# A change to a kernel

A Trainium2 kernel in raw Bass. Each change is traced through the code before it is run; then its result is given, and at the end why.

## The inputs

From the reference program:

~~~python
kernel_name = 'mk_decoder_preln_d1_seqx_r4_b667c4'
~~~

The reference program's inputs, by name, type and shape:

~~~text
x: float32 [4, 512, 256]
ctx_1024: float32 [4, 1601, 256]
L0_attn_Wz_f: float32 [256, 256]
L0_attn_bz_f: float32 [256]
L0_attn_Wh_f: float32 [256, 256]
L0_attn_bh_f: float32 [256]
L0_attn_Wz_b: float32 [256, 256]
L0_attn_bz_b: float32 [256]
L0_attn_Wh_b: float32 [256, 256]
L0_attn_bh_b: float32 [256]
L0_attn_W_out: float32 [512, 256]
L0_attn_b_out: float32 [256]
L0_xattn_Wq: float32 [256, 256]
L0_xattn_Wk: float32 [256, 256]
L0_xattn_Wv: float32 [256, 256]
L0_ffn_Wq: float32 [256, 512]
L0_ffn_bq: float32 [512]
L0_ffn_bn_gamma: float32 [64]
L0_ffn_bn_beta: float32 [64]
L0_ffn_sub_key0: float32 [32, 32]
L0_ffn_sub_key1: float32 [32, 32]
L0_ffn_expert_down: float32 [256, 256]
L0_ffn_expert_up: float32 [256, 256]
~~~

## The kernel

This version passes the check below. Parts that the changes do not touch are left out, as marked.

~~~python
import concourse.bass as bass
from concourse import mybir
from contextlib import ExitStack
F32 = mybir.dt.float32
F32R = mybir.dt.float32r
ALU = mybir.AluOpType
ACT = mybir.ActivationFunctionType
AX = mybir.AxisListType
P = 128
BATCH, SEQ, D = 4, 512, 256
TOKENS = BATCH * SEQ
TPB = SEQ // P
TILES = TOKENS // P
DC = D // P
CTX = 1601
CT = -(-CTX // P)
CLAST = CTX - (CT - 1) * P
CPAD = CTX + CTX % 2
PIECES = DC * -(-CTX // SEQ) + (CT - 1) // 2 + 1
# ... lines 20 to 22 left out
HEADS, QD = 8, 64
HALF = QD // 2
KEYS, TOPK, EXPERTS = 32, 4, 256
QC = HEADS * QD // P
ATT_SCALE = float(D) ** -0.5
class Stage:
# ... lines 29 to 34 left out
    def sem(self, name):
        return self.ctx.enter_context(self.nc.semaphore(f"{self.name}_{name}"))
def context_pieces(d, keep, b):
# ... lines 38 to 40 left out
    for k in range(DC):
        for a in range(0, CTX, SEQ):
            e = min(a + SEQ, CTX)
# ... lines 44 to 58 left out
def rstd_head(dve, link, var, ve):
    link(dve.tensor_scalar(ve, var, LN_EPS, None, ALU.add))
def rstd_tail(dve, link, ve, root, y, t, u, rstd):
    link(dve.reciprocal(y, root))
    link(dve.tensor_tensor(t, y, y, ALU.mult))
    link(dve.scalar_tensor_tensor(out=u, in0=t, scalar=-0.5, in1=ve, op0=ALU.mult, op1=ALU.mult))
    return dve.scalar_tensor_tensor(out=rstd, in0=u, scalar=1.5, in1=y, op0=ALU.add, op1=ALU.mult)
def stage_gru(nc, keep, d):
# ... lines 67 to 69 left out
    with ExitStack() as ctx:
        st = Stage(nc, ctx, "gru")
# ... lines 72 to 77 left out
        bias = st.sb("bias", [P, 4, DC])
# ... lines 79 to 85 left out
        xTh = st.sb("xTh", [P, 2, DC, SEQ], F32R)
        xTl = st.sb("xTl", [P, 2, DC, SEQ], F32R)
        z, c, sg, r, g = (st.sb(n, [P, 2, SEQ]) for n in ("z", "c", "sg", "r", "g"))
        hT = st.sb("hT", [P, 2, 2 * DC, SEQ])
        pT = st.ps("pT", [P, DC, SEQ])
        pP = st.ps("pP", [P, 4, SEQ])
# ... lines 92 to 94 left out
        ld_x = [st.sem(f"ld_x{b}") for b in range(BATCH)]
        ld_w, ld_wa, ld_small, ld_wout, ld_ctx = (st.sem(n) for n in ("ld_w", "ld_wa", "ld_small", "ld_wout", "ld_ctx"))
        dve_chain, ident_set, ident_ready = st.sem("dve_chain"), st.sem("ident_set"), st.sem("ident_ready")
        ve_ready, root_ready, nbias_ready = st.sem("ve_ready"), st.sem("root_ready"), st.sem("nbias_ready")
        wh_ready, wl_ready = st.sem("wh_ready"), st.sem("wl_ready")
        prep_mm, prep_hi, prep_lo = st.sem("prep_mm"), st.sem("prep_hi"), st.sem("prep_lo")
        xn_ready, xT_mm, xTh_ready, xTl_ready = (st.sem(n) for n in ("xn_ready", "xT_mm", "xTh_ready", "xTl_ready"))
        proj_mm, gates, relu_ready, g_ready, zg_ready, h_ready = (
            st.sem(n) for n in ("proj_mm", "gates", "relu_ready", "g_ready", "zg_ready", "h_ready"))
        ve2_ready, x0_mm, x0_high, x0_low, q0_mm, q0_high = (
            st.sem(n) for n in ("ve2_ready", "x0_mm", "x0_high", "x0_low", "q0_mm", "q0_high"))
        xb_ready, out_mm, x2_ready = st.sem("xb_ready"), st.sem("out_mm"), st.sem("x2_ready")
        ld_piece = [st.sem(f"ld_piece{n}") for n in range(RAW)]
        piece_hi, piece_lo, pad_set = st.sem("piece_hi"), st.sem("piece_lo"), st.sem("pad_set")
# ... lines 109 to 114 left out
        with nc.Block() as block:
# ... lines 116 to 126 left out
            def _(pool):
# ... lines 128 to 138 left out
                for b in range(BATCH):
                    for u in range(UNITS):
# ... lines 141 to 147 left out
                        pool.tensor_tensor(z[:, u % 2], z[:, u % 2], g[:, u % 2], ALU.mult).then_inc(zg_ready, 1)
                        if u == 1:
                            pool.wait_ge(xn_ready, b + 1)
                            xb = x_all[:, b * TPB:(b + 1) * TPB, :]
                            pool.tensor_tensor(xb, xb, bout[:].unsqueeze(1).broadcast_to([P, TPB, D]),
                                               ALU.add).then_inc(xb_ready, 1)
            @block.scalar
            def _(act):
                for m, n in enumerate(("Wz_f", "Wh_f", "Wz_b", "Wh_b")):
                    act.dma_start(w[:, m], d[n].rearrange("(k p) n -> p k n", p=P)).then_inc(ld_w, 16)
                act.dma_start(bias[:], d["gate_bias"]).then_inc(ld_small, 16)
# ... lines 159 to 183 left out
                for b in range(BATCH):
                    for u in range(UNITS):
# ... lines 186 to 194 left out
                        act.activation(z[:, u % 2], zp, ACT.Sigmoid,
                                       bias=bias[:, 2 * way, ch:ch + 1]).then_inc(gates, 1)
                        act.activation(c[:, u % 2], zp, ACT.Sigmoid, scale=-1.0,
                                       bias=nbias[:, 2 * way, ch:ch + 1]).then_inc(gates, 1)
# ... lines 199 to 201 left out
                        act.activation(sg[:, u % 2], pP[:, (2 * n + 1) % 4], ACT.Sigmoid,
                                       bias=bias[:, 2 * way + 1, ch:ch + 1]).then_inc(gates, 1)
# ... lines 204 to 214 left out
            def _(dve):
# ... lines 216 to 227 left out
                def normalise(b):
                    if b >= 2:
                        dve.wait_ge(xT_mm, b - 1)
                    for t in range(TPB):
                        i = b * TPB + t
                        last = dve.tensor_scalar(xn[:, b % 2, t], x_all[:, i], mv1[:, i, 0:1], rstd[:, i:i + 1],
                                                 ALU.subtract, ALU.mult)
# ... lines 235 to 244 left out
                for n, (a, e) in enumerate(groups):
# ... lines 246 to 248 left out
                    dve.tensor_scalar(ve[:, a:e], mv1[:, a:e, 1], LN_EPS, None, ALU.add).then_inc(ve_ready, 1)
# ... lines 250 to 256 left out
                dve.tensor_scalar(nbias[:], bias[:], -1.0, None, ALU.mult).then_inc(nbias_ready, 1)
# ... lines 258 to 262 left out
                def scan(b, u):
# ... lines 264 to 268 left out
                    keepg, add = c[:, u % 2], z[:, u % 2]
                    if u >= DC:
                        keepg, add = c[:, u % 2, ::-1], z[:, u % 2, ::-1]
                    dve.tensor_tensor_scan(hT[:, b % 2, u], keepg, add, 0.0, ALU.mult, ALU.add).then_inc(h_ready, 1)
                def residual(b):
                    dve.wait_ge(xb_ready, b + 1)
                    xb = x_all[:, b * TPB:(b + 1) * TPB, :]
                    if b < BATCH - 1:
                        for n in range(2):
                            dve.wait_ge(out_mm, TPB * b + 2 * (n + 1))
                            last = dve.tensor_tensor(xb[:, 2 * n:2 * n + 2], pO[:, n], xb[:, 2 * n:2 * n + 2], ALU.add)
                    else:
                        for t in range(TPB):
                            dve.wait_ge(out_mm, TPB * b + t + 1)
                            last = dve.tensor_tensor(xb[:, t], last_bank(t), xb[:, t], ALU.add)
# ... lines 284 to 287 left out
                for b in range(BATCH):
                    for u in range(UNITS):
# ... lines 290 to 292 left out
                        dve.tensor_scalar(r[:, u % 2], hp, bias[:, 2 * way + 1, ch:ch + 1], 0.0,
                                          ALU.add, ALU.max).then_inc(relu_ready, 1)
# ... lines 295 to 297 left out
                        dve.scalar_tensor_tensor(out=g[:, u % 2], in0=sg[:, u % 2], scalar=0.5, in1=r[:, u % 2],
                                                 op0=ALU.min, op1=ALU.add).then_inc(g_ready, 1)
# ... lines 300 to 305 left out
                        if u == 0 and b >= 2:
                            residual(b - 2)
                            if b == 2:
                                dve.tensor_scalar(ve[:, 0:TPB], mv2[:, 0:TPB, 1], LN_EPS, None, ALU.add)\
# ... lines 310 to 317 left out
                for t in range(TPB):
                    last = dve.tensor_scalar(xn[:, 0, t], x_all[:, t], mv2[:, t, 0:1], rstd[:, t:t + 1],
                                             ALU.subtract, ALU.mult)
# ... lines 321 to 402 left out
def stage_attention(nc, keep, d):
# ... lines 404 to 407 left out
    KB = -(-CPAD // SEQ)
    RING = 3
    GROUPS = [range(i, min(i + 4, CT)) for i in range(0, CT, 4)]
    NG = len(GROUPS)
# ... lines 412 to 435 left out
    with ExitStack() as ctx:
        st = Stage(nc, ctx, "att")
        ve, root, y0, t0, u0, rstd = (st.sb(n, [P, TILES]) for n in ("ve", "root", "y0", "t0", "u0", "rstd"))
        xn = st.sb("xn", [P, TPB, D])
        qT1 = [st.sb(n, [P, DC, SEQ], F32R) for n in ("qT1h", "qT1l")]
        qT = (qT0, qT1)
# ... lines 442 to 451 left out
        pS = st.ps("pS", [P, KB * SEQ])
        pA = st.ps("pA", [P, SEQ])
        pR = st.ps("pR", [P, RING, SEQ])
        dve_chain, root_ready, ve_ready, xn_ready = (st.sem(n) for n in ("dve_chain", "root_ready", "ve_ready", "xn_ready"))
        ld_piece = [st.sem(f"ld_piece{n}") for n in range(RAW)]
        piece_hi, piece_lo, pad_set = st.sem("piece_hi"), st.sem("piece_lo"), st.sem("pad_set")
        bank_full, bank_high, bank_free = st.sem("bank_full"), st.sem("bank_high"), st.sem("bank_free")
        score_mm, max_ready, exp_ready, rinv_ready = (st.sem(n) for n in ("score_mm", "max_ready", "exp_ready", "rinv_ready"))
        value_mm, val_ready, x3_ready = st.sem("value_mm"), st.sem("val_ready"), st.sem("x3_ready")
# ... lines 461 to 469 left out
        def half(it, which, n):
# ... lines 471 to 474 left out
            if kind == "Q":
                return qT[a % 2][which][:, i], bank
            if kind == "P":
                rows = CLAST if GROUPS[i][-1] == CT - 1 else P
                m = len(GROUPS[i])
                return pT[which][0:rows, GROUPS[i][0]:GROUPS[i][0] + m], \
                    bank[0:rows, 0:m * P].rearrange("p (t n) -> p t n", n=P)
            return vT[which][:, a % 2], bank[:, 0:DC * P].rearrange("p (t n) -> p t n", n=P)
        def wait_overwrite(eng, it):
            kind, a, i = it
            if kind == "X" and a >= 2:
                eng.wait_ge(bank_full, place[("Q", a - 1, DC - 1)] + 1)
            elif kind == "Q" and a >= 2:
                eng.wait_ge(score_mm, KB * TPB * (a - 1))
            elif kind == "P" and a >= 1:
                eng.wait_ge(value_mm, NG * (a - 1) + i + 1)
            elif kind == "V" and a >= 2:
                eng.wait_ge(bank_full, place[("O", a - 2, 0)] + 1)
        with nc.Block() as block:
# ... lines 494 to 512 left out
            def _(act):
# ... lines 514 to 521 left out
                def values(g):
# ... lines 523 to 526 left out
                    act.activation(val[:, g % 2], pA[:, 0:D], ACT.Copy, scale=rinv[:, g % 2:g % 2 + 1])\
                        .then_inc(val_ready, 1)
                for g in range(TILES + 2):
                    if 0 <= g - 2 < TILES:
                        values(g - 2)
                    for it in SLOTS[g]:
                        if it[0] == "E":
# ... lines 534 to 537 left out
                            act.activation(prob[:, g % 2], pS[:, 0:CTX], ACT.Exp, bias=nmax[:, g % 2:g % 2 + 1],
                                           scale=ATT_SCALE, accum_out=rowsum[:, g % 2:g % 2 + 1]).then_inc(exp_ready, 1)
                        elif it[0] not in "AO":
# ... lines 541 to 553 left out
            def _(dve):
# ... lines 555 to 562 left out
                def normalise(b):
                    if b >= 2:
                        dve.wait_ge(bank_full, place[("X", b - 1, DC - 1)] + 1)
                    for t in range(TPB):
                        i = (b % BATCH) * TPB + t
                        mv = mv2 if b < BATCH else mv3
                        last = dve.tensor_scalar(xn[:, t], x_all[:, i], mv[:, i, 0:1], rstd[:, i:i + 1],
                                                 ALU.subtract, ALU.mult)
# ... lines 571 to 577 left out
                def output(g):
                    n = place[("O", g, 0)]
                    dve.wait_ge(bank_full, n + 1)
                    dve.tensor_tensor(x_all[:, g], pR[:, n % RING, 0:D], x_all[:, g], ALU.add).then_inc(bank_free, 1)
# ... lines 582 to 584 left out
                def row_max(g):
                    h = g % 2
                    for j in range(KB):
                        dve.wait_ge(score_mm, KB * g + j + 1)
                        last = dve.tensor_reduce(mx[:, h, j:j + 1], pS[:, j * SEQ:min((j + 1) * SEQ, CTX)], AX.X, ALU.max)
                    link(last)
                    link(dve.tensor_reduce(tmax[:, h:h + 1], mx[:, h], AX.X, ALU.max))
                    dve.tensor_scalar(nmax[:, h:h + 1], tmax[:, h:h + 1], -ATT_SCALE, None, ALU.mult).then_inc(max_ready, 1)
# ... lines 593 to 598 left out
                dve.tensor_scalar(ve[:, TPB:], mv2[:, TPB:, 1], LN_EPS, None, ALU.add).then_inc(ve_ready, 1)
                for g in range(TILES + 2):
# ... lines 601 to 608 left out
                    for it in SLOTS[g]:
                        if it[0] == "O":
                            output(it[1])
                        elif it[0] not in "AE":
# ... lines 613 to 618 left out
                    if g == TPB + 1:
                        dve.wait_ge(x3_ready, TPB)
                        dve.tensor_scalar(ve[:, 0:TPB], mv3[:, 0:TPB, 1], LN_EPS, None, ALU.add).then_inc(ve_ready, 1)
# ... lines 622 to 626 left out
            def _(pe):
                def scores(g):
                    b, t = g // TPB, g % TPB
                    if b >= 1:
                        pe.wait_ge(bank_free, place[("Q", b, DC - 1)] + 1)
                    if b >= 1 and t == 0:
                        pe.wait_ge(piece_lo, PIECES * b)
                        pe.wait_ge(pad_set, 2)
                    if g >= 1:
                        pe.wait_ge(exp_ready, g)
                    for j in range(KB):
                        a, e = j * SEQ, min((j + 1) * SEQ, CPAD)
                        split_products(pe, pS[:, a:e], [
                            (tuple(q[:, k, t * P:(t + 1) * P] for q in qT[b % 2]),
                             (cTh[b % 2][:, k, a:e], cTl[b % 2][:, k, a:e])) for k in range(DC)]).then_inc(score_mm, 1)
                def item(it):
                    kind, a, i = it
                    if kind == "A":
# ... lines 645 to 647 left out
                        for kt in GROUPS[i]:
# ... lines 649 to 664 left out
                    elif kind == "Q":
# ... lines 666 to 669 left out
                    elif kind == "P":
                        pe.wait_ge(exp_ready, a + 1)
                        for m, kt in enumerate(GROUPS[i]):
# ... lines 673 to 675 left out
                    elif kind == "V":
# ... lines 677 to 684 left out
                for g in range(TILES + 2):
                    if g < TILES:
                        scores(g)
# ... lines 688 to 690 left out
def stage_ffn(nc, keep, d):
    x_all, ident, mv3 = keep["x"], keep["ident"], keep["mv3"]
    wqh, wql = keep["wqh"], keep["wql"]
    PER = 2
    GROUPS = TILES // PER
    HALVES = 2 * HEADS
# ... lines 697 to 699 left out
    COLS = PER * P
    WEIGH, SUM = 5, 3
    PB = 3
    QS = BATCH * QC
    ES = BATCH * DC
    with ExitStack() as ctx:
        st = Stage(nc, ctx, "ffn")
# ... lines 707 to 709 left out
        bq = st.sb("bq", [P, QC])
# ... lines 711 to 718 left out
        xTs = [keep["xT0"]] + [[st.sb(f"xT{b}{n}", [P, DC, SEQ], F32R) for n in "hl"] for b in range(1, BATCH)]
        qT = st.sb("qT", [P, QC, TOKENS])
        gT = st.sb("gT", [P, DC, TOKENS])
        stats = st.sb("stats", [P, QS, 6])
        mv, avg = st.sb("mv", [P, 2]), st.sb("avg", [P, 2])
        nmean, diff, bve, broot, by, bt, bu, brstd = (
            st.sb(n, [P, 1]) for n in ("nmean", "diff", "bve", "broot", "by", "bt", "bu", "brstd"))
        bn = st.sb("bn", [P, 2])
        sq = st.sb("sq", [P, QC, COLS])
        n2, nroot, ny, nt, nu, ninv = (st.sb(n, [P, 2, PER * HALVES]) for n in ("n2", "nroot", "ny", "nt", "nu", "ninv"))
        s = st.sb("s", [P, 2, PER, HALVES, ROW])
        picked = st.sb("picked", [P, PER, HALVES, ROW])
        top = st.sb("top", [P, 2, PER, HALVES, 2 * TOPK])
        e = st.sb("e", [P, 2, PER, HALVES, KEYS])
        etop = st.sb("etop", [P, 2, PER, HALVES, TOPK])
        total = st.sb("total", [P, PER, HEADS, 2])
        inv = st.sb("inv", [P, PER, HEADS, 2])
        both = st.sb("both", [P, PER * HEADS])
        raw1 = st.sb("raw1", [P, PER * HEADS, FIRSTS])
        sum1, rest, restn = (st.sb(n, [P, PER, HEADS]) for n in ("sum1", "rest", "restn"))
        first = st.sb("first", [P, 2, PER, HEADS, FIRSTS])
        second = st.sb("second", [P, 2, PER, HEADS, KEYS])
        clamped = st.sb("clamped", [P, 2, PER])
# ... lines 742 to 744 left out
        pT = pW = st.ps("pT", [P, DC, SEQ])
        pO = st.ps("pO", [P, 2, SEQ])
        pS = st.ps("pS", [P, 2, SEQ])
        pK = pN = st.ps("pK", [P, SEQ])
        pB = st.ps("pB", [P, SEQ])
        def query_bank(n):
            return pO[:, n % 4] if n % 4 < 2 else pS[:, n % 4 - 2]
        def expert_bank(m):
            return pO[:, m % 4] if m % 4 < 2 else pT[:, m % 4 - 2]
        ld_down, ld_small, ld_key, ld_up = st.sem("ld_down"), st.sem("ld_small"), st.sem("ld_key"), st.sem("ld_up")
        zeroed, pair_ready, const_ready, dve_chain = (st.sem(n) for n in ("zeroed", "pair_ready", "const_ready", "dve_chain"))
        ve_ready, root_ready, down_high, down_low = (st.sem(n) for n in ("ve_ready", "root_ready", "down_high", "down_low"))
        keyn_ready, key_mm, key_ready = st.sem("keyn_ready"), st.sem("key_mm"), st.sem("key_ready")
        xn_ready, xT_mm, xTh_ready, xTl_ready = (st.sem(n) for n in ("xn_ready", "xT_mm", "xTh_ready", "xTl_ready"))
        query_mm, query_read, expert_mm, gelu_ready = (
            st.sem(n) for n in ("query_mm", "query_read", "expert_mm", "gelu_ready"))
        mv_ready, avg_mm, bn_ready = st.sem("mv_ready"), st.sem("avg_mm"), st.sem("bn_ready")
        sq_ready, q_ready, norm_mm, n2_ready, nroot_ready = (
            st.sem(n) for n in ("sq_ready", "q_ready", "norm_mm", "n2_ready", "nroot_ready"))
        score_mm, s_ready, top_ready, e_ready, etop_ready = (
            st.sem(n) for n in ("score_mm", "s_ready", "top_ready", "e_ready", "etop_ready"))
        weights_ready, prod_ready, prod_done, weight_mm, h_ready, out_mm = (
            st.sem(n) for n in ("weights_ready", "prod_ready", "prod_done", "weight_mm", "h_ready", "out_mm"))
# ... lines 768 to 773 stand in the diff
            n, t = i // PER, i % PER
            shape = [P, b - a, FIRSTS, KEYS]
            return eng.tensor_tensor(prod[:, i % PB, a:b].rearrange("p h (i j) -> p h i j", j=KEYS),
                                     first[:, n % 2, t, a:b].unsqueeze(3).broadcast_to(shape),
                                     second[:, n % 2, t, a:b].unsqueeze(2).broadcast_to(shape), ALU.mult)
        with nc.Block() as block:
            @block.sync
            def _(sp):
                sp.dma_start(bq[:], d["fbq"]).then_inc(ld_small, 16)
                sp.dma_start(affine[:], d["bn"]).then_inc(ld_small, 16)
                sp.dma_start(down[:], d["downT"].rearrange("(k p) n -> p k n", p=P)).then_inc(ld_down, 16)
                sp.wait_ge(zeroed, 1)
                for h in range(2):
                    for half in range(2):
                        q = (2 * h + half) * HALF
# ... lines 789 to 795 left out
            @block.gpsimd
            def _(pool):
                pool.memset(key[:], 0.0).then_inc(zeroed, 1)
                pool.memset(pair[:], 0.0).then_inc(pair_ready, 1)
                pool.memset(group_of[:], 0.0).then_inc(const_ready, 1)
                for n, off in enumerate((0, QD, -QD)):
                    pool.wait_ge(pair_ready, n + 1)
                    pool.affine_select(out=pair[:], in_=pair[:], compare_op=ALU.not_equal, fill=0.5, base=off,
                                       pattern=[[-1, P]], channel_multiplier=1).then_inc(pair_ready, 1)
                pool.wait_ge(const_ready, 1)
                pool.wait_ge(pair_ready, 4)
                for q in range(4):
# ... lines 808 to 813 stand in the diff
                for i in range(TILES):
                    n, t = i // PER, i % PER
                    if t == 0:
                        for j in range(max(i - ADD, 0), i - ADD + PER):
                            add_output(j)
                    pool.wait_ge(weights_ready, n + 1)
                    if i >= PB:
                        pool.wait_ge(weight_mm, i - PB + 1)
                    if i < LASTS:
                        outer(pool, i, 0, HEADS // 2).then_inc(prod_ready, 1)
                        pool.wait_ge(prod_ready, i + 1)
                        last = prod[:, i % PB, 0, EXPERTS - 1:EXPERTS]
                        pool.tensor_tensor(last, last, clamped[:, n % 2, t:t + 1], ALU.add).then_inc(prod_done, 1)
# ... lines 827 to 832 left out
            def _(act):
# ... lines 834 to 841 left out
                for b in range(BATCH):
                    for j in range(QC):
                        n = b * QC + j
                        act.wait_ge(query_mm, n + 1)
                        act.activation(qT[:, j, b * SEQ:(b + 1) * SEQ], query_bank(n), ACT.Identity,
                                       bias=bq[:, j:j + 1]).then_inc(query_read, 1)
                        if j == 1 and b + 1 < BATCH:
                            high(b + 1)
                    if b == 0:
                        act.wait_ge(ve_ready, 2)
                        act.activation(kroot[:], k2[:], ACT.Sqrt).then_inc(root_ready, 1)
                        act.wait_ge(ld_down, 16)
                        act.activation(dnh[:], down[:], ACT.Copy).then_inc(down_high, 1)
                act.wait_ge(ve_ready, 3)
                act.activation(broot[:], bve[:], ACT.Sqrt).then_inc(root_ready, 1)
                def normed(n):
                    for c in range(QC):
                        q = qT[:, c, n * COLS:(n + 1) * COLS]
                        act.activation(q, q, ACT.Identity, scale=bn[:, 0:1], bias=bn[:, 1:2]).then_inc(q_ready, 1)
                def squared(n):
                    if n >= 1:
                        act.wait_ge(norm_mm, n)
                    for c in range(QC):
                        act.wait_ge(q_ready, QC * n + c + 1)
                        last = act.activation(sq[:, c], qT[:, c, n * COLS:(n + 1) * COLS], ACT.Square)
                    last.then_inc(sq_ready, 1)
                def norm_root(n):
                    act.wait_ge(n2_ready, n + 1)
                    act.activation(nroot[:, n % 2], n2[:, n % 2], ACT.Sqrt).then_inc(nroot_ready, 1)
                def exponentials(i):
                    n, t = i // PER, i % PER
                    act.wait_ge(s_ready, i + 1)
                    if n >= 2:
                        act.wait_ge(weights_ready, n - 1)
                    act.activation(e[:, n % 2, t], s[:, n % 2, t, :, 0:KEYS], ACT.Exp).then_inc(e_ready, 1)
                def read_output(i):
                    act.wait_ge(out_mm, i + 1)
# ... lines 879 to 895 stand in the diff
                        if i - WEIGH - 1 >= 0:
# ... lines 897 to 904 stand in the diff
            def _(dve):
                chained = [0]
                def note(ins):
                    ins.then_inc(dve_chain, 1)
                    chained[0] += 1
                    return chained[0]
                def need(count):
                    dve.wait_ge(dve_chain, count)
                def link(ins):
                    need(note(ins))
                def normalise(b):
                    if b >= 3:
                        dve.wait_ge(xT_mm, b - 2)
                    for t in range(TPB):
                        i = b * TPB + t
                        last = dve.tensor_scalar(xn[:, b % 2, t], x_all[:, i], mv3[:, i, 0:1], rstd[:, i:i + 1],
                                                 ALU.subtract, ALU.mult)
# ... lines 922 to 927 left out
                dve.tensor_scalar(ve[:, TPB:], mv3[:, TPB:, 1], LN_EPS, None, ALU.add).then_inc(ve_ready, 1)
# ... lines 929 to 932 left out
                link(dve.tensor_tensor(keysq[:], key[:], key[:], ALU.mult))
                link(dve.tensor_reduce(ku[:], keysq[:], AX.X, ALU.add))
                dve.tensor_scalar(k2[:], ku[:], NORM_EPS ** 2, None, ALU.max).then_inc(ve_ready, 1)
                for b in range(BATCH):
                    for j in range(QC):
                        n = b * QC + j
                        dve.wait_ge(query_read, n + 1)
                        last = dve.bn_stats(stats[:, n], qT[:, j, b * SEQ:(b + 1) * SEQ])
# ... lines 941 to 944 left out
                    if b == 0:
# ... lines 946 to 948 left out
                        dve.tensor_scalar(keyn[:], key[:], kinv[:], None, ALU.mult).then_inc(keyn_ready, 1)
# ... lines 950 to 955 left out
                dve.bn_aggr(mv[:], stats[:]).then_inc(mv_ready, 1)
                dve.wait_ge(avg_mm, 1)
                dve.tensor_scalar(avg[:, 1:2], pB[:, 1:2], BN_EPS, None, ALU.add)
                dve.tensor_scalar(nmean[:], pB[:, 0:1], -1.0, None, ALU.mult)
                link(dve.tensor_tensor(diff[:], mv[:, 0:1], pB[:, 0:1], ALU.subtract))
                dve.tensor_scalar(bve[:], diff[:], diff[:], avg[:, 1:2], ALU.mult, ALU.add).then_inc(ve_ready, 1)
                dve.wait_ge(ve_ready, 3)
                dve.wait_ge(root_ready, 3)
                link(rstd_tail(dve, link, bve[:], broot[:], by[:], bt[:], bu[:], brstd[:]))
                link(dve.tensor_tensor(bn[:, 0:1], affine[:, 0:1], brstd[:], ALU.mult))
                dve.tensor_scalar(bn[:, 1:2], bn[:, 0:1], nmean[:], affine[:, 1:2], ALU.mult, ALU.add).then_inc(bn_ready, 1)
                dve.wait_ge(bn_ready, 1)
                def normed(n):
                    for c in range(QC):
                        q = qT[:, c, n * COLS:(n + 1) * COLS]
                        dve.tensor_scalar(q, q, bn[:, 0:1], bn[:, 1:2], ALU.mult, ALU.add).then_inc(q_ready, 1)
                def squares(n):
                    dve.wait_ge(norm_mm, n + 1)
                    dve.tensor_scalar(n2[:, n % 2], pN[:, 0:PER * HALVES], NORM_EPS ** 2, None, ALU.max)\
                        .then_inc(n2_ready, 1)
                def inverse_norm_steps(n):
                    h = n % 2
                    yy, t, u = ny[:, h], nt[:, h], nu[:, h]
                    dve.wait_ge(nroot_ready, n + 1)
                    a = note(dve.reciprocal(yy, nroot[:, h]))
                    yield
                    need(a)
                    a = note(dve.tensor_tensor(t, yy, yy, ALU.mult))
                    yield
                    need(a)
                    a = note(dve.scalar_tensor_tensor(out=u, in0=t, scalar=-0.5, in1=n2[:, h], op0=ALU.mult,
                                                      op1=ALU.mult))
                    yield
                    need(a)
# ... lines 990 to 996 stand in the diff
                    need(norms_at[n])
                    if n >= 2:
                        dve.wait_ge(e_ready, PER * (n - 1))
                    scale = ninv[:, h, t * HALVES:(t + 1) * HALVES].unsqueeze(2).broadcast_to([P, HALVES, KEYS])
                    dve.tensor_tensor(s[:, h, t, :, 0:KEYS], pS[:, i % 2].rearrange("p (g k) -> p g k", k=KEYS),
                                      scale, ALU.mult).then_inc(s_ready, 1)
                    between()
                    dve.wait_ge(s_ready, i + 1)
                    if n >= 2:
                        dve.wait_ge(etop_ready, n - 1)
                    for g in range(HALVES):
                        last = dve.max(top[:, h, t, g], s[:, h, t, g])
                    last.then_inc(top_ready, 1)
                    dve.wait_ge(top_ready, i + 1)
# ... lines 1011 to 1017 stand in the diff
                    ex = e[:, h].rearrange("p t (h s) k -> p (t h) s k", s=2)
                    dve.wait_ge(etop_ready, n + 1)
                    sums = note(dve.tensor_reduce(total[:].rearrange("p t h s -> p (t h s)"),
                                                  etop[:, h].rearrange("p t g k -> p (t g) k"), AX.X, ALU.add))
                    dve.wait_ge(e_ready, PER * (n + 1))
                    need(picked_at[PER * n + PER - 1])
                    own = note(dve.scalar_tensor_tensor(out=raw1[:], in0=mark[:, :, 0, 0:FIRSTS], scalar=ABOVE / 2,
                                                        in1=ex[:, :, 0, 0:FIRSTS], op0=ALU.is_gt, op1=ALU.mult))
                    need(sums)
                    inverse = note(dve.reciprocal(inv[:], total[:]))
                    if n >= 2:
                        dve.wait_ge(prod_done, 2 * PER * (n - 1))
                    dve.scalar_tensor_tensor(out=second[:, h].rearrange("p t h k -> p (t h) k"),
                                             in0=mark[:, :, 1, 0:KEYS], scalar=ABOVE / 2, in1=ex[:, :, 1],
                                             op0=ALU.is_gt, op1=ALU.mult)
                    need(own)
                    owned = note(dve.tensor_reduce(sum1[:].rearrange("p t h -> p (t h)"), raw1[:], AX.X, ALU.add))
                    need(inverse)
                    product = note(dve.tensor_tensor(both[:].rearrange("p (t h) -> p t h", t=PER), inv[:, :, :, 0],
                                                     inv[:, :, :, 1], ALU.mult))
# ... lines 1038 to 1042 left out
                    left = note(dve.tensor_tensor(restn[:], rest[:], inv[:, :, :, 0], ALU.mult))
                    next(norm_step)
                    need(left)
                    dve.tensor_reduce(clamped[:, h], restn[:], AX.X, ALU.add)
                    need(product)
                    dve.tensor_tensor(first[:, h].rearrange("p t h i -> p (t h) i"), raw1[:],
                                      both[:].unsqueeze(2).broadcast_to([P, PER * HEADS, FIRSTS]),
                                      ALU.mult).then_inc(weights_ready, 1)
                    next(norm_step)
                def shared_products(i):
                    n, t = i // PER, i % PER
                    dve.wait_ge(weights_ready, n + 1)
                    dve.wait_ge(weight_mm, i - PB + 1)
                    a = note(outer(dve, i, 0, 1))
                    outer(dve, i, 1, SHARE)
                    last = prod[:, i % PB, 0, EXPERTS - 1:EXPERTS]
                    need(a)
                    dve.tensor_tensor(last, last, clamped[:, n % 2, t:t + 1], ALU.add).then_inc(prod_done, 1)
                def weigh(i):
                    dve.wait_ge(weight_mm, i + 1)
                    if i >= 2:
                        dve.wait_ge(out_mm, i - 1)
                    dve.tensor_tensor(hT[:, i % 2], pW[:, i % 2, 0:DC * P].rearrange("p (c n) -> p c n", n=P),
                                      gT[:, :, i * P:(i + 1) * P], ALU.mult).then_inc(h_ready, 1)
                def output(i):
                    dve.wait_ge(out_mm, i + 1)
                    dve.wait_ge(y_ready, i)
                    dve.tensor_tensor(x_all[:, i], pO[:, i % 2, 0:D], x_all[:, i], ALU.add).then_inc(y_ready, 1)
                norms_at, picked_at = [], []
                normed(0)
                normed(1)
# ... lines 1074 to 1094 stand in the diff
                def transposes(b):
                    pe.wait_ge(xn_ready, b)
                    if b >= 2:
                        pe.wait_ge(xTl_ready, b - 1)
                    for k in range(DC):
                        for t in range(TPB):
                            last = pe.transpose(pT[:, k, t * P:(t + 1) * P], xn[:, b % 2, t, k * P:(k + 1) * P],
                                                ident[:])
                    last.then_inc(xT_mm, 1)
                def expert_product(m):
                    b, c = m // DC, m % DC
                    if m < 2:
                        pe.wait_ge(query_read, QS - 3 + m)
                    elif m < 4:
                        pe.wait_ge(xTl_ready, BATCH - 1)
                    else:
                        pe.wait_ge(gelu_ready, m - 3)
                    split_products(pe, expert_bank(m), [
                        ((dnh[:, k, c * P:(c + 1) * P], dnl[:, k, c * P:(c + 1) * P]), (xTs[b][0][:, k], xTs[b][1][:, k]))
                        for k in range(DC)]).then_inc(expert_mm, 1)
                def norms(n):
                    pe.wait_ge(sq_ready, n + 1)
                    if n >= 1:
                        pe.wait_ge(n2_ready, n)
                    for t in range(PER):
                        for c in range(QC):
                            a = t * HALVES + 4 * c
                            last = pe.matmul(pN[:, a:a + 4], sq[:, c, t * P:(t + 1) * P], group_of[:], start=True, stop=True)
                    last.then_inc(norm_mm, 1)
                def scores(i):
                    pe.wait_ge(q_ready, QC * (i // PER + 1))
                    if i >= 2:
                        pe.wait_ge(s_ready, i - 1)
                    for c in range(QC):
                        last = pe.matmul(pS[:, i % 2, c * P:(c + 1) * P], qT[:, c, i * P:(i + 1) * P], keyT[:],
                                         start=True, stop=True)
                    last.then_inc(score_mm, 1)
                def sum_heads(i):
                    if i >= 2:
                        pe.wait_ge(h_ready, i - 1)
                    pe.wait_ge(prod_done, 2 * (i + 1))
                    for c in range(DC):
                        for h in range(HEADS):
                            last = pe.matmul(pW[:, i % 2, c * P:(c + 1) * P], prod[:, i % PB, h, c * P:(c + 1) * P],
                                             ident[:], start=(h == 0), stop=(h == HEADS - 1))
                    last.then_inc(weight_mm, 1)
                def mix(i):
                    pe.wait_ge(h_ready, i + 1)
                    if i >= 2:
                        if i - 2 < POOL_ADDS:
                            pe.wait_ge(out_read, i - 1)
                        else:
                            pe.wait_ge(y_ready, i - 1)
                    for c in range(DC):
                        last = pe.matmul(pO[:, i % 2, 0:D], hT[:, i % 2, c], up[:, c], start=(c == 0), stop=(c == DC - 1))
                    last.then_inc(out_mm, 1)
                for b in range(BATCH):
                    if b >= 1:
                        pe.wait_ge(xTl_ready, b)
                    for j in range(QC):
                        n = b * QC + j
# ... lines 1156 to 1165 left out
                pe.wait_ge(down_low, 1)
                expert_product(0)
                pe.wait_ge(pair_ready, 4)
                pe.wait_ge(mv_ready, 1)
                pe.matmul(pB[:, 0:2], pair[:], mv[:], start=True, stop=True).then_inc(avg_mm, 1)
                for m in range(1, 3):
                    expert_product(m)
                pe.wait_ge(const_ready, 6)
                pe.wait_ge(key_ready, 1)
                pe.wait_ge(query_read, QS)
                scores(0)
                norms(0)
# ... lines 1178 to 1197 stand in the diff
        keep = {"x": st.sb("x", [P, TILES, D]), "ident": st.sb("ident", [P, P]), "mv2": st.sb("mv2", [P, TILES, 2]),
                "mv3": st.sb("mv3", [P, TILES, 2])}
        for n in ("Mh", "Ml", "WvTh", "WvTl"):
            keep[n] = st.sb(n, [P, DC, D], F32R)
        for n in ("wqh", "wql"):
            keep[n] = st.sb(n, [P, DC, QC * P], F32R)
        keep["xT0"] = [st.sb(n, [P, DC, SEQ], F32R) for n in ("xT0h", "xT0l")]
        with ExitStack() as inner:
            att = Stage(nc, inner, "context")
            keep["raw"] = att.sb("raw", [P, RAW, SEQ])
            keep["qT0"] = [att.sb(n, [P, DC, SEQ], F32R) for n in ("qT0h", "qT0l")]
            def halves(i):
# ... lines 1210 to 1232 left out
def layout(np, i):
    def by_feature(v):
        return v.reshape(-1, P).T
    a = {"x": i["x"], "ctx": i["ctx_1024"], "ctxT": i["ctx_1024"].transpose(0, 2, 1),
# ... lines 1237 to 1241 left out
         "bn": np.stack([np.concatenate([i["L0_ffn_bn_gamma"]] * 2), np.concatenate([i["L0_ffn_bn_beta"]] * 2)], 1),
# ... lines 1243 to 1246 left out
def kernel(**inputs):
# ... lines 1248 to 1254 left out
    d["out"] = nc.dram_tensor("out", (BATCH, SEQ, D), F32, kind="ExternalOutput").ap()
# ... lines 1256 to 1258 left out
~~~

## The check

Each version is built for the chip and then run in the instruction-level simulator with its race detector on. The run must end, and the outputs must be finite and agree with the reference within bounds. A version can fail by a data race, a semaphore race, a deadlock, NaN or inf, wrong values, a read of memory that it has not written, or a refusal by the build. The simulator fills memory that was never written with NaN and refuses most reads of bytes that still belong to an earlier tile.

## Change 1, to the kernel above

~~~diff
--- before.py
+++ after.py
@@ -768,6 +768,8 @@
         out_read, y_ready, stored = st.sem("out_read"), st.sem("y_ready"), st.sem("stored")
         ADD = WEIGH + 2
         POOL_ADDS = TILES - WEIGH
+        FIRST_ACT = 4
+        LAG = TILES - WEIGH + 1
         LASTS = TILES - PER
         SHARE = 5
         def outer(eng, i, a, b):
@@ -808,6 +810,11 @@
                     pool.memset(group_of[q * HALF:(q + 1) * HALF, q:q + 1], 1.0).then_inc(const_ready, 1)
                 pool.wait_ge(const_ready, 5)
                 pool.memset(s[:, :, :, :, KEYS:ROW], ABOVE).then_inc(const_ready, 1)
+                pool.wait_ge(bn_ready, 1)
+                for n in range(2, FIRST_ACT):
+                    for c in range(QC):
+                        q = qT[:, c, n * COLS:(n + 1) * COLS]
+                        pool.tensor_scalar(q, q, bn[:, 0:1], bn[:, 1:2], ALU.mult, ALU.add).then_inc(q_ready, 1)
                 def add_output(i):
                     pool.wait_ge(out_read, i + 1)
                     pool.tensor_tensor(x_all[:, i], y[:, i % 2], x_all[:, i], ALU.add).then_inc(y_ready, 1)
@@ -879,17 +886,16 @@
                     if i >= 2:
                         act.wait_ge(y_ready, i - 1)
                     act.activation(y[:, i % 2], pO[:, i % 2, 0:D], ACT.Copy).then_inc(out_read, 1)
-                squared(0)
-                norm_root(0)
-                squared(1)
-                for m in range(ES):
-                    b, c = m // DC, m % DC
-                    act.wait_ge(expert_mm, m + 1)
-                    act.activation(gT[:, c, b * SEQ:(b + 1) * SEQ], expert_bank(m), ACT.Gelu).then_inc(gelu_ready, 1)
+                for n in range(2):
+                    squared(n)
+                    norm_root(n)
+                squared(2)
                 for n in range(GROUPS):
                     if n >= 1 and n + 1 < GROUPS:
-                        normed(n + 1)
-                        squared(n + 1)
+                        if n + 1 >= FIRST_ACT:
+                            normed(n + 1)
+                        if n + 1 > 2:
+                            squared(n + 1)
                     for t in range(PER):
                         i = PER * n + t
                         exponentials(i)
@@ -897,8 +903,14 @@
                             read_output(i - WEIGH - 1)
                     act.wait_ge(top_ready, PER * (n + 1))
                     act.activation(etop[:, n % 2], top[:, n % 2, :, :, TOPK:], ACT.Exp).then_inc(etop_ready, 1)
-                    if n + 1 < GROUPS:
+                    if n >= 1 and n + 1 < GROUPS:
                         norm_root(n + 1)
+                    if n == 0:
+                        for m in range(ES):
+                            b, c = m // DC, m % DC
+                            act.wait_ge(expert_mm, m + 1)
+                            act.activation(gT[:, c, b * SEQ:(b + 1) * SEQ], expert_bank(m), ACT.Gelu)\
+                                .then_inc(gelu_ready, 1)
                 for i in range(TILES - WEIGH - 1, POOL_ADDS):
                     read_output(i)
             @block.vector
@@ -990,7 +1002,7 @@
                     norms_at.append(note(dve.scalar_tensor_tensor(out=ninv[:, h], in0=u, scalar=1.5, in1=yy,
                                                                   op0=ALU.add, op1=ALU.mult)))
                     yield
-                def top_scores(i, between, after):
+                def top_scores(i, between):
                     n, t = i // PER, i % PER
                     h = n % 2
                     dve.wait_ge(score_mm, i + 1)
@@ -1011,7 +1023,6 @@
                     for g in range(HALVES):
                         last = dve.match_replace(picked[:, t, g], top[:, h, t, g], s[:, h, t, g], ABOVE)
                     picked_at.append(note(last))
-                    after()
                 def weights(n, norm_step):
                     h = n % 2
                     mark = picked[:].rearrange("p t (h s) k -> p (t h) s k", s=2)
@@ -1074,21 +1085,23 @@
                 squares(0)
                 for _ in inverse_norm_steps(0):
                     pass
+                squares(1)
                 dve.wait_ge(const_ready, 6)
                 for i in range(TILES):
                     n, t = i // PER, i % PER
-                    top_scores(i, lambda: weigh(i - WEIGH) if i >= WEIGH else None, lambda: None)
+                    top_scores(i, lambda: weigh(i - WEIGH) if i >= WEIGH else None)
+                    if i == TILES - 1:
+                        weigh(i - WEIGH + 1)
                     if t == PER - 1:
-                        if n + 1 < GROUPS:
+                        if 1 <= n and n + 1 < GROUPS:
                             squares(n + 1)
                         weights(n, inverse_norm_steps(n + 1) if n + 1 < GROUPS else iter(range(PER * 2)))
-                for i in range(TILES - WEIGH, TILES):
+                for i in range(TILES - WEIGH + 1, TILES):
+                    if i - LAG < PER:
+                        shared_products(LASTS + i - LAG)
+                    weigh(i)
                     if i - 1 >= POOL_ADDS:
                         output(i - 1)
-                    if i == TILES - WEIGH:
-                        shared_products(LASTS)
-                        shared_products(LASTS + 1)
-                    weigh(i)
                 output(TILES - 1)
             @block.tensor
             def _(pe):
@@ -1178,20 +1191,29 @@
                 scores(1)
                 expert_product(3)
                 norms(1)
+                scores(2)
+                norms(2)
+                scores(3)
                 for m in range(4, ES):
                     expert_product(m)
                 pe.wait_ge(gelu_ready, ES)
                 pe.wait_ge(ld_up, 16)
-                for i in range(TILES + WEIGH + 1):
+                for i in range(TILES):
                     n, t = i // PER, i % PER
-                    if t == 0 and 1 <= n and n + 1 < GROUPS:
+                    if t == 0 and 2 <= n and n + 1 < GROUPS:
                         norms(n + 1)
-                    if 1 <= i and i + 1 < TILES:
+                    if 3 <= i and i + 1 < TILES:
                         scores(i + 1)
-                    if 0 <= i - WEIGH - 1 < TILES:
+                    if 0 <= i - WEIGH - 1:
                         mix(i - WEIGH - 1)
-                    if 0 <= i - SUM < TILES:
+                    if 0 <= i - SUM:
                         sum_heads(i - SUM)
+                mix(TILES - WEIGH - 1)
+                for i in range(TILES - SUM, TILES):
+                    mix(i - 2)
+                    sum_heads(i)
+                mix(TILES - 2)
+                mix(TILES - 1)
 def program(nc, d, upto="all"):
     with ExitStack() as ctx:
         st = Stage(nc, ctx, "keep")
~~~

### Trace

1. The hunks in order.
 - Constants: FIRST_ACT = 4, LAG = TILES - WEIGH + 1 = 12.
 - Pool: waits `bn_ready`, then normalises `qT` columns of groups 2 and 3 in place, with eight increments of `q_ready`.
 - Act prologue: squared(0), norm_root(0), squared(1), norm_root(1), squared(2). The gelu loop moves to the end of n == 0.
 - Act loop: normed only from group 4, squared only from group 3, norm_root(n+1) only for n >= 1.
 - DVE top_scores: loses `after`.
 - DVE loop: squares(1) moves to the prologue, weigh(11) moves before weights(7), and the tail interleaves shared_products.
 - PE: scores(2), norms(2), scores(3) come early. The tail reorders mix and sum_heads on `pO` and `pW`.

2. Constants: TILES 16, PER 2, GROUPS 8, QC 4, DC 2, COLS 256, POOL_ADDS 11, LASTS 14, PB 3, ES 8, QS 16.

3. Pool hunk, operands. `pool.tensor_scalar(q, q, bn[:, 0:1], bn[:, 1:2], ...)` is all SBUF fp32, with no PSUM. Pool follows `pool.wait_ge(bn_ready, 1)`, and the increment sits on the DVE instruction that writes bn[:, 1:2]. bn[:, 0:1] was linked before it. `qT` was fully written by Act before bn_stats, which precedes bn_ready. The read is covered.

4. Pool hunk, can it starve anyone? bn_ready needs avg_mm, which needs PE's `pair_ready` 4 and `mv_ready` 1. Pool issues the pair work before the new wait, and const_ready 6 as well. No cycle here.

5. Who increments `q_ready` now? DVE's normed(0) and normed(1) give eight, Pool gives eight for groups 2 and 3, and Act gives the rest from group 4. Before the change Act supplied group 2 onward, and Act reached normed(2) only after squared(1) had waited for `q_ready` 8, so DVE's eight always came first. What orders Pool's eight behind DVE's eight now? Pool's only new wait is bn_ready 1. DVE passes `dve.wait_ge(bn_ready, 1)` and starts normed(0) from the same event. The two engines are independent streams, as the Trainium skill's architecture overview says, so their increments interleave freely.

6. Run the consumers. Act squared(0), c = 0: `act.wait_ge(q_ready, QC * n + c + 1)` waits for 1. Either DVE's first increment (group 0, chunk 0) or Pool's first (group 2, chunk 0) meets it. For c = 3 it waits for 4: two from DVE and two from Pool suffice, with chunks 2 and 3 of group 0 not yet normalised. Act then reads `qT[:, c, 0:256]` while DVE may be writing it. In squared(1), c = 3, the wait is for 8, and five from DVE plus three from Pool meet it.

7. Does another wait on those paths cover the gap? Squared(0) has none for n = 0. PE scores(0) follows const_ready 6, key_ready, and query_read 16, then `pe.wait_ge(q_ready, QC * (i // PER + 1))` = 4; none of these follows DVE's normed(0). PE norms(0) needs sq_ready, but scores(0) is issued before it. So PE too can read columns of group 0 before DVE writes them. Nothing closes the suspicion. The count of 4 or 8 is reachable by different sets of increments.

8. The converse: group 2 wait. squared(2) waits for 9 to 12. 9 can be DVE's eight plus Pool's first, or fewer DVE ones. By then norm_root(1) has waited n2_ready 2, which DVE signals after its normed(1) in program order. At that point DVE's eight are in, so 9..12 means Pool's own chunks in order. Those later waits are sound; the early ones are not.

9. PE scores(4) at i = 3 waits 12. Scores(6) waits 16. Act's normed(4) happens at n = 3, after squared(3) waited 16 at n = 2, so Act's increments come after Pool's. That handoff holds.

10. Prologue deadlock check. PE norms(1) needs sq_ready 2 and n2_ready 1; DVE squares(0) provides it. DVE squares(1) needs norm_mm 2. PE reaches norms(1) through expert_product(3), which needs xTl_ready 3 only. Act norm_root(1) gets n2_ready 2, squared(2) gets norm_mm 2. PE scores(2) needs s_ready 1 from top_scores(0), whose scores(0) is done. norms(2) needs sq_ready 3; scores(3) needs s_ready 2. All advance.

11. Gelu at n == 0: Act waits expert_mm 1..8 after etop(0). PE expert_product(4) needs gelu_ready 1, reached since product 0 is done. DVE weights(0) takes etop_ready 1 and nroot_ready 2, both earlier. DVE squares(2) at i = 3 needs norm_mm 3, issued before scores(3). Act norm_root(2) at n = 1 follows. Closed.

12. `pO` bank reuse: mix(0) at PE i = 6 comes after `pe.wait_ge(gelu_ready, ES)`, so gelu reads of `pO` are over. sum_heads into pT at i = 3 is also behind it.

13. Tail. PE i = 15: mix(9), sum_heads(12). Then mix(10); mix(11), sum(13); mix(12), sum(14); mix(13), sum(15); mix(14); mix(15). mix(11) needs h_ready 12. DVE weigh(11) runs after top_scores(15), with weight_mm 12 from PE i = 14 and out_mm 10 from mix(9). Met. mix(11) needs out_read 10, given by Act at i = 15.

14. DVE i = 12: shared_products(14) needs weight_mm 12; weigh(12) needs 13 and out_mm 11; output(11) needs out_mm 12 and y_ready 11. i = 13: shared_products(15) needs weight_mm 13, then weigh(13) needs 14 and out_mm 12, and output(12) needs out_mm 13. mix(13) needs y_ready 12 from output(11). i = 14 and 15 run likewise, with output(15) last. No cycle. Pool's lines for the last two tiles are partly left out.

15. Weighing. The one fault is `q_ready`: two unordered engines increment it from bn_ready on, and the waits for 1 to 4 (Act, PE) and 5 to 8 can be met by Pool in DVE's place. The lack of order holds on every schedule. Its consequence is Act or PE reading `qT` group 0 or 1 while DVE has yet to write it, a data race of the same origin; the first description to fit is a wait that different increments can meet. The forecast is a semaphore race.

Verdict before the run: it fails with a semaphore race (chance of passing: 5 in 100).

### Result

The version failed with a semaphore race.

~~~text
SemaphoreRace: Activation (I-4492) waits for semaphore $194 ffn_q_ready >= 1, which can be met by DVE (I-4810) (incremented it to 1) and also by Pool (I-4322) (incremented it to 9), Pool (I-4323) (incremented it to 10), Pool (I-4324) (incremented it to 11), Pool (I-4325) (incremented it to 12), Pool (I-4326) (incremented it to 13), Pool (I-4327) (incremented it to 14), Pool (I-4328) (incremented it to 15), Pool (I-4329) (incremented it to 16): on hardware the wait may pass after either.
~~~

## Trying a fix

Steps 5 and 6 found it: Activation I-4492 is squared(0)'s wait for ffn_q_ready 1. DVE's I-4810 is the intended increment, while Pool's I-4322 to I-4329 are its eight from groups 2 and 3. Pool must start them only after DVE's eight, which also covers scores(0) and squared(1).

~~~diff
--- before.py
+++ after.py
@@ -812,4 +812,5 @@
                 pool.memset(s[:, :, :, :, KEYS:ROW], ABOVE).then_inc(const_ready, 1)
                 pool.wait_ge(bn_ready, 1)
+                pool.wait_ge(q_ready, 2 * QC)
                 for n in range(2, FIRST_ACT):
                     for c in range(QC):
~~~

Pool's increments 9 to 16 now follow the DVE increments 1 to 8, and Act's begin after squared(3) waited for 16, so each count has one origin. DVE's eight need only bn_ready, so no cycle forms, and the bound of 8 has no other source. What remains is a fault hidden behind the first, most likely in the rearranged tail, where Pool's partly left-out lines share prod_done with DVE. Chance of passing: 82 in 100.

The patched version passed the check.

The pass confirms that ordering Pool's eight increments behind DVE's eight closes the fault and that no second one showed; the patched version was not run on a chip. It cures the fault. It gives up the overlap of Pool's groups 2 and 3 with DVE's groups 0 and 1, whose columns are disjoint. A semaphore of Pool's own, with the waits split by group, would likely keep it.

## Why change 1 failed

The rule comes from how a wait for at least a count works. An increment that the wait did not count is safe when it is ordered after the wait, or after the increments that the wait counted. It races when it is ordered after neither and can stand in for one that the wait counted. Before the change Act itself supplied group 2 onward, and it reached `normed(2)` only after `squared(1)` had waited for 8.

A chip could be harmed (not run). The Trainium skill's architecture overview calls the engines independent, synchronised only by semaphores. Two DVE and two Pool increments make 4, so Act or PE could read chunks 2 and 3 of group 0 before DVE has normalised them.

The trace in hindsight. The forecast of the trace was right, and by the true cause. Step 5 and the `squared(0)` part of step 6 decided it. The message confirms the first of these waits, Act's for 1; it does not name the PE waits of step 7.

The last sentence of step 6, the end of step 8 and step 15 are false about the waits for 5 to 8 and about group 1. Before `squared(1)`, Act runs `norm_root(0)`, which waits for `n2_ready` 1; DVE signals that in `squares(0)`, after `normed(0)` and `normed(1)` in its own order. DVE's eight increments are then all in, so Pool cannot stand in for them there. PE's `scores(2)` and `scores(3)`, which wait for 8, come after `norms(1)`, which also waits for `n2_ready` 1. Only group 0 could be read too early.

The counts of steps 8 to 14 agree with the code: `squared(2)` waits for 9 to 12, `scores(4)` for 12, `mix(13)` for `y_ready` 12 from `output(11)`. The patched version leaves the tail of steps 13 and 14 as the change wrote it, and its pass agrees with the finding of no cycle there. Step 14 had left Pool's last tiles open because its lines are partly left out, and the pass shows no fault in them.

To carry over. When part of a loop moves to another engine but keeps incrementing the same counting semaphore, check for each wait that every increment it does not count is ordered after the wait, or after the increments that it counts. If one is ordered after neither and can stand in for one that the wait counts, the count does not say whose data is ready.
